# A change to a kernel

A Trainium2 kernel in raw Bass. Each change is traced through the code before it is run; then its result is given, and at the end why.

## The inputs

From the reference program:

~~~python
kernel_name = 'mk_conv_attn_hybrid_d4_conv_nhwc1024_r4_eb88f5'
~~~

The reference program's inputs, by name, type and shape:

~~~text
x: float32 [8, 16, 32, 256]
L0_conv_Wt: float32 [128, 256]
L0_conv_Wp: float32 [128, 256]
L0_conv_Wg: float32 [128, 256]
L0_conv_Ww: float32 [256, 128]
L0_conv_gamma: float32 [256]
L0_conv_beta: float32 [256]
L1_conv_Wt: float32 [128, 256]
L1_conv_Wp: float32 [128, 256]
L1_conv_Wg: float32 [128, 256]
L1_conv_Ww: float32 [256, 128]
L1_conv_gamma: float32 [256]
L1_conv_beta: float32 [256]
L2_attn_W_qkv: float32 [256, 384]
L2_attn_W_o: float32 [256, 256]
L2_ffn_proj_w: float32 [8, 256]
L2_ffn_proj_b: float32 [8]
L2_ffn_expert_bias: float32 [8]
L2_ffn_fc1_w: float32 [8, 512, 256]
L2_ffn_fc1_b: float32 [8, 512]
L2_ffn_fc2_w: float32 [8, 256, 512]
L2_ffn_fc2_b: float32 [8, 256]
L2_ffn_sh1_w: float32 [1024, 256]
L2_ffn_sh1_b: float32 [1024]
L2_ffn_sh2_w: float32 [256, 1024]
L2_ffn_sh2_b: float32 [256]
L3_attn_Wq: float32 [256, 256]
L3_attn_Wk: float32 [64, 256]
L3_attn_Wv: float32 [64, 256]
L3_attn_Wo: float32 [256, 256]
L3_attn_Wkc: float32 [4, 16]
L3_attn_Wg_slc: float32 [16, 256]
L3_attn_Wg_swa: float32 [16, 256]
L3_ffn_w1: float32 [8, 256, 1024]
L3_ffn_b1: float32 [8, 1024]
L3_ffn_w2: float32 [8, 1024, 256]
L3_ffn_b2: float32 [8, 256]
L3_ffn_gate_w: float32 [256, 8]
L3_ffn_gate_b: float32 [8]
L3_ffn_expert_biases: float32 [8]
~~~

## The kernel

This version passes the check below. Parts that the changes do not touch are left out, as marked.

~~~python
from contextlib import ExitStack
import numpy as np
import concourse.bass as bass
from concourse import mybir
F32 = mybir.dt.float32
F32R = mybir.dt.float32r
BF16 = mybir.dt.bfloat16
I32 = mybir.dt.int32
U32 = mybir.dt.uint32
ALU = mybir.AluOpType
ACT = mybir.ActivationFunctionType
AX = mybir.AxisListType
ds = bass.ds
P = 128
B, T, N, C = 8, 16, 32, 256
LAT = C // 2
S = T * N
TOK = B * S
KC = C // P
NT = TOK // P
TB = S // P
NH, NKV, HD = 16, 4, 16
GR = NH // NKV
# ... lines 24 to 32 left out
LN_EPS = 1e-5
# ... lines 34 to 60 left out
class Order:
    def __init__(self, engine, semaphore, base=0):
        self.engine, self.semaphore, self.base, self.n = engine, semaphore, base, 0
    def did(self, instruction):
        instruction.then_inc(self.semaphore, 1)
        self.n += 1
        return self.n
    def wait(self):
        self.engine.wait_ge(self.semaphore, self.base + self.n)
# ... lines 70 to 89 left out
    def sb(self, name, shape, dt, ctx=None):
        return (ctx or self.ctx).enter_context(self.nc.sbuf_tensor(name, shape, dt))
    def ps(self, name, shape, dt, ctx):
        return ctx.enter_context(self.nc.psum_tensor(name, shape, dt))
    def sem(self, name):
        semaphore = self.nc.alloc_semaphore(name=name)
        self.sems.append(semaphore)
        return semaphore
# ... lines 98 to 114 left out
    def start(self, sp):
        for to, source in self.pairs:
            sp.dma_start(to, source).then_inc(self.loaded, 16)
    def wait(self, engine):
        engine.wait_ge(self.loaded, 16 * len(self.pairs))
def load_tokens(net, ahead):
    nc = net.nc
    with ExitStack() as ctx:
# ... lines 123 to 130 left out
        with nc.Block() as block:
# ... lines 132 to 152 left out
            def _(act):
                with act.Fori(0, B // 2) as i:
                    for p in range(2):
                        act.wait_ge(turned_ready, i * 2 + p + 1)
                        act.activation(net.xT[:, 0, ds((i * 2 + p) * S, S)], turned[:, p, 0, :],
                                       ACT.Copy).then_inc(copied_a, 1)
# ... lines 159 to 165 left out
def inverse_root(s, dve, var, root, out, tmp, sqrt_asked, sqrt_done):
    s.wait()
    dve.tensor_copy(root, var).then_inc(sqrt_asked, 1)
# ... lines 169 to 195 left out
def conv_block(net, layer, to_tokens, weights, ahead=None):
    nc = net.nc
    n_ = f"L{layer}"
    with ExitStack() as ctx:
        sb = lambda name, shape, dt=F32: net.sb(f"{n_}_{name}", shape, dt, ctx)
        sem = lambda name: net.sem(f"{n_}_{name}")
# ... lines 202 to 214 left out
        mv = sb("mv", [P, KC, 2])
# ... lines 216 to 222 left out
        w_turned = sem("w_turned")
        w_ready = sem("w_ready")
# ... lines 225 to 249 left out
        mean, var, root, inv, scale, shift, tmp = (norm[:, j, :] for j in range(7))
        with nc.Block() as block:
# ... lines 252 to 256 left out
            def _(pe):
                weights.wait(pe)
# ... lines 259 to 264 left out
                last.then_inc(w_turned, 1)
                pe.wait_ge(w_ready, 2)
# ... lines 267 to 329 left out
                if to_tokens:
                    def turn(b, p, first):
                        pe.wait_ge(bn_done_a, b + 1)
                        pe.wait_ge(bn_done_v, b + 1)
                        if not first:
                            pe.wait_ge(bn_copied, b - 1)
                        dst = (ps_out, ps_s)[p]
                        for t in range(TB):
                            for c in range(KC):
                                last = pe.transpose(dst[:, t // 2, (t % 2) * C + c * P:(t % 2) * C + (c + 1) * P],
                                                    normed[p][:, c, t * P:(t + 1) * P], net.ident[:, :])
                        last.then_inc(bn_turned, 1)
# ... lines 342 to 347 left out
            def _(act):
                def fetch(b, p, first):
                    if not first:
                        act.wait_ge(projected, b * 3 - 3)
                    act.activation(xb_parts[p][0][:, :, :], net.xT[:, :, ds(b * S, S)], ACT.Copy).then_inc(xb_ready, 1)
                def copy_projections(b, p, first):
                    for j, (src, dst) in enumerate(((ps_theta, theta), (ps_phi, phi), (ps_g, g))):
# ... lines 355 to 357 left out
                        act.activation(dst[p][0][:], src[:], ACT.Copy).then_inc(proj_copied, 1)
                def copy_st(b, p):
                    act.wait_ge(st_ready, b + 1)
                    act.activation(st[p][0][:, :], ps_st[:, :], ACT.Copy).then_inc(st_copied, 1)
                def copy_mixed(b, p, first):
                    if not first:
                        act.wait_ge(st_ready, b - 1)
                    for kb in range(TB):
                        act.wait_ge(masked, b * TB + kb + 1)
                        act.activation(mixed[p][0][:, kb, :], mixed_full[p][:, kb, :], ACT.Copy).then_inc(mixed_high, 1)
# ... lines 368 to 373 left out
                act.wait_ge(w_ready, 2)
# ... lines 375 to 386 left out
                act.activation(root, root, ACT.Sqrt).then_inc(sqrt_done, 1)
                act.wait_ge(norm_ready, 1)
                if not to_tokens:
                    act.activation(net.xT[:, 0, :], net.xT[:, 0, :], ACT.Identity, bias=shift[:, 0:1],
                                   scale=scale[:, 0:1]).then_inc(bn_done_a, 1)
                else:
                    def norm0(b, p, first):
                        if not first:
                            act.wait_ge(bn_turned, b - 1)
                        act.activation(normed[p][:, 0, :], net.xT[:, 0, ds(b * S, S)], ACT.Identity,
                                       bias=shift[:, 0:1], scale=scale[:, 0:1]).then_inc(bn_done_a, 1)
                    def take(b, p):
                        act.wait_ge(bn_turned, b + 1)
                        act.activation(net.x[:, ds(b * TB, TB), :], (ps_out, ps_s)[p][:, :, :].rearrange(
                            "p b (t c) -> p (b t) c", c=C), ACT.Copy).then_inc(bn_copied, 1)
# ... lines 402 to 437 left out
            def _(dve):
                dve.wait_ge(w_turned, 1)
# ... lines 440 to 448 left out
                last.then_inc(w_ready, 2)
                weights.wait(dve)
# ... lines 451 to 512 left out
                dve.tensor_tensor(shift, affine[:, 1, :], tmp, ALU.subtract).then_inc(norm_ready, 1)
# ... lines 514 to 541 left out
def layer_norm(net, tag, ahead):
    nc = net.nc
    with ExitStack() as ctx:
        sb = lambda name, shape, dt=F32: net.sb(f"{tag}_{name}", shape, dt, ctx)
        sem = lambda name: net.sem(f"{tag}_{name}")
        mv = sb("mv", [P, NT, 2])
        var, root, rstd, tmp = (sb(n, [P, NT]) for n in ("var", "root", "rstd", "tmp"))
# ... lines 549 to 555 left out
        with nc.Block() as block:
            @block.vector
            def _(dve):
                for t in range(NT):
                    dve.bn_aggr(mv[:, t, :], net.stats[:, t, :]).then_inc(aggr_step, 1)
# ... lines 561 to 565 left out
                def normalise(b, p, first):
                    if not first:
                        dve.wait_ge(turned_ready, b - 1)
                    for t in range(TB):
                        last = dve.tensor_scalar(normed[p][:, t, :], net.x[:, ds(b * TB + t, 1), :],
                                                 mv[:, ds(b * TB + t, 1), 0], rstd[:, ds(b * TB + t, 1)],
                                                 ALU.subtract, ALU.mult)
                    last.then_inc(normed_ready, 1)
# ... lines 574 to 579 left out
            def _(pe):
                def turn(b, p, first):
                    pe.wait_ge(normed_ready, b + 1)
                    if not first:
                        pe.wait_ge(copied, b - 1)
                    for c in range(KC):
                        for t in range(TB):
                            last = pe.transpose(turned[:, p, c, t * P:(t + 1) * P],
                                                normed[p][:, t, c * P:(c + 1) * P], net.ident[:, :])
                    last.then_inc(turned_ready, 1)
# ... lines 590 to 595 left out
            def _(act):
                act.wait_ge(sqrt_asked, 1)
                act.activation(root[:, :], root[:, :], ACT.Sqrt).then_inc(sqrt_done, 1)
                with act.Fori(0, B // 2) as i:
                    for p in range(2):
                        act.wait_ge(turned_ready, i * 2 + p + 1)
                        act.activation(net.by_element[:, ds(i * 2 + p, 1), :, :], turned[:, ds(p, 1), :, :],
                                       ACT.Copy).then_inc(copied, 1)
# ... lines 604 to 621 left out
def project_plain(net, weights, ahead, scratch, values):
    nc = net.nc
    tag = "L2_qkv"
    KV = NKV * HD
    PAIRS = B // 2
    with ExitStack() as ctx:
        sb = lambda name, shape, dt=F32: net.sb(f"{tag}_{name}", shape, dt, ctx)
        sem = lambda name: net.sem(f"{tag}_{name}")
# ... lines 630 to 638 left out
        ps_turned = net.ps(f"{tag}_ps_turned", [P, TB, P], F32, ctx)
        w_ready = sem("w_ready")
        q_ready, q_high, q_rested, q_middle, q_low = (sem(f"q_{n}") for n in ("ready", "high", "rested", "middle", "low"))
        k_ready, k_high, k_rested, k_middle, k_low = (sem(f"k_{n}") for n in ("ready", "high", "rested", "middle", "low"))
        v_ready, v_copied, v_turned, values_ready = (sem(n) for n in ("v_ready", "v_copied", "v_turned", "values_ready"))
        q_written = [sem(f"q_written{p}") for p in range(2)]
        k_written = [sem(f"k_written{p}") for p in range(2)]
        with nc.Block() as block:
# ... lines 647 to 671 left out
            def _(pe):
                pe.wait_ge(w_ready, 1)
# ... lines 674 to 689 left out
                def turn(i):
                    pe.wait_ge(v_copied, i + 1)
                    if i:
                        pe.wait_ge(values_ready, i)
                    for t in range(TB):
                        last = pe.transpose(ps_turned[:, t, :], v_full[i % 2][:, t * P:(t + 1) * P], net.ident[:, :])
                    last.then_inc(v_turned, 1)
                for i in range(PAIRS):
# ... lines 698 to 703 left out
                    project_pair(i, ps_v, C + KV).then_inc(v_ready, 1)
                turn(PAIRS - 1)
            @block.scalar
            def _(act):
                def high_q(b):
# ... lines 709 to 711 left out
                    act.activation(q_parts[b % 2][:, :, 0, :], ps_q[b % 2][:, :, :], ACT.Copy).then_inc(q_high, 1)
                def middle_q(b):
                    act.wait_ge(q_rested, b + 1)
                    act.activation(q_parts[b % 2][:, :, 1, :], q_rest[b % 2][:, :, :], ACT.Copy).then_inc(q_middle, 1)
                for i in range(PAIRS):
# ... lines 717 to 720 left out
                    act.activation(k_parts[i % 2][:, 0, :], ps_k[:, :], ACT.Copy).then_inc(k_high, 1)
# ... lines 722 to 724 left out
                    act.activation(k_parts[i % 2][:, 1, :], k_rest[:, :], ACT.Copy).then_inc(k_middle, 1)
# ... lines 726 to 728 left out
                    act.activation(v_full[i % 2][:, :], ps_v[:, :], ACT.Copy).then_inc(v_copied, 1)
                    middle_q(2 * i + 1)
            @block.vector
            def _(dve):
                weights.wait(dve)
                plain = weights.plain
                for k in range(KC):
                    dve.tensor_copy(w[:, k, 0:C].rearrange("p (g d h) -> p g d h", g=NKV, h=GR),
                                    plain[:, k, 0:C].rearrange("p (g h d) -> p g d h", g=NKV, h=GR))
                dve.tensor_copy(w[:, :, C:], plain[:, :, C:]).then_inc(w_ready, 1)
# ... lines 739 to 748 left out
                def take_values(i):
                    dve.wait_ge(v_turned, i + 1)
                    dve.tensor_copy(values[:, 2 * i * NKV:2 * (i + 1) * NKV, :, :],
                                    ps_turned[:, :, :].rearrange("p t (u d) -> p u t d", d=HD)
                                    ).then_inc(values_ready, 1)
                for i in range(PAIRS):
                    rest_q(2 * i)
                    if i:
                        take_values(i - 1)
# ... lines 758 to 768 left out
                take_values(PAIRS - 1)
def project_rotary(net, source, weights, ahead, scratch, values, gates):
    nc = net.nc
    tag = "L3_qkv"
    KV = NKV * HD
    HALF = NKV * HD // 2
    VG = KV + 2 * NH
    FOURS = B // 4
    with ExitStack() as ctx:
        sb = lambda name, shape, dt=F32: net.sb(f"{tag}_{name}", shape, dt, ctx)
        sem = lambda name: net.sem(f"{tag}_{name}")
        w = sb("w", [P, KC, C + KV + VG])
        parts = [sb(f"parts{p}", [P, 3, 2, S], BF16) for p in range(3)]
        turned_by = [sb(f"turned_by{p}", [P, 2, S]) for p in range(2)]
        sines = sb("sines", [P, 2, S])
# ... lines 784 to 790 stand in the diff
        ps_turned = net.ps(f"{tag}_ps_turned", [P, TB, P], F32, ctx)
        ps_w = ps_q[1]
        mv = sb("mv", [P, NT, 2])
        var, root, rstd, tmp, shift = (sb(n, [P, NT]) for n in ("var", "root", "rstd", "tmp", "shift"))
        normed = [sb(f"normed{p}", [P, TB, C]) for p in range(2)]
        w_in, wg_in, rope = weights.w_in, weights.wg_in, weights.rope
        loaded = [sem(f"loaded{b}") for b in range(B)]
        rope_in = sem("rope_in")
        measured, pooled, step = sem("measured"), sem("pooled"), sem("step")
        root_asked, root_done, scaled = sem("root_asked"), sem("root_done"), sem("scaled")
        normed_ready, x_turned, x_copied = sem("normed_ready"), sem("x_turned"), sem("x_copied")
        w_turned, w_ready = sem("w_turned"), sem("w_ready")
        ready, vg_ready, vg_copied, vg_turned = (sem(n) for n in ("ready", "vg_ready", "vg_copied", "vg_turned"))
# ... lines 804 to 811 stand in the diff
        N_OF = len(order)
        DMAS = {n: 6 if isinstance(o, str) else 4 for n, o in enumerate(order)}
        def written_by(n):
# ... lines 815 to 830 stand in the diff
                for n, o in enumerate(order):
                    sp.wait_ge(low, n + 1)
                    src = parts[n % 3]
                    if isinstance(o, str):
                        at = 4 * int(o[1]) * KV
                        for a in range(3):
                            to = scratch["k"][a, at:at + 4 * KV, :].rearrange("(v c d) t -> c v d t", c=2, d=HD // 2)
                            for c in range(2):
                                sp.dma_start(to[c], src[:, a, c, :]).then_inc(written[n % 3], 16)
                    else:
                        for g in range(NKV):
                            sp.dma_start(scratch["q"][o * NKV + g, :, :].rearrange("(e r) t -> r e t", e=6),
# ... lines 843 to 846 left out
            def _(pe):
                weights.wait(pe)
                for k in range(KC):
                    for j in range(3):
                        pe.transpose(ps_w[:, k, j * P:(j + 1) * P], w_in[:, j, k * P:(k + 1) * P], net.ident[:, :])
                    last = pe.transpose(ps_w[:, k, 3 * P:3 * P + 2 * NH], wg_in[:, k * P:(k + 1) * P],
                                        net.ident[0:2 * NH, 0:2 * NH])
                last.then_inc(w_turned, 1)
                def turn_x(b):
                    pe.wait_ge(normed_ready, b + 1)
                    if b:
                        pe.wait_ge(x_copied, b)
                    for c in range(KC):
                        for t in range(TB):
                            last = pe.transpose(ps_x[:, c, t * P:(t + 1) * P],
                                                normed[b % 2][:, t, c * P:(c + 1) * P], net.ident[:, :])
                    last.then_inc(x_turned, 1)
                def project_k(i, n):
                    pe.wait_ge(x_copied, 4 * i + 4)
                    pe.wait_ge(sined, n - 1)
                    for c in range(2):
                        for k in range(KC):
                            for u in range(4):
                                b = 4 * i + u
                                last = pe.matmul(bank_of(n)[32 * u:32 * u + 32, c, :],
                                                 w[:, k, C + HALF * c:C + HALF * (c + 1)],
# ... lines 873 to 884 left out
                def project_vg(b):
                    if b:
                        pe.wait_ge(vg_copied, b)
                    for k in range(KC):
                        last = pe.matmul(ps_vg[:, :], w[:, k, C + KV:], net.channels(b)[:, k, :],
                                         start=k == 0, stop=k == KC - 1)
                    last.then_inc(vg_ready, 1)
                def turn(b):
# ... lines 893 to 916 stand in the diff
                def copy_vg(b):
                    act.wait_ge(vg_ready, b + 1)
# ... lines 919 to 929 stand in the diff
                        act.wait_ge(written[n % 3], written_by(n - 3))
                    act.activation(parts[n % 3][:, 0, :, :], turned_by[n % 2][:, :, :], ACT.Copy).then_inc(high, 1)
                def split_middle(n):
                    act.wait_ge(rested, n + 1)
# ... lines 934 to 942 stand in the diff
                        u = b * TB + t
                        last = act.activation(normed[b % 2][:, t, :], net.x[:, u, :], ACT.Identity,
                                              bias=shift[:, u:u + 1], scale=rstd[:, u:u + 1])
                    last.then_inc(normed_ready, 1)
                def copy_x(b):
                    act.wait_ge(x_turned, b + 1)
# ... lines 949 to 961 stand in the diff
                    if n:
                        split_middle(n - 1)
# ... lines 964 to 1004 stand in the diff
                    s.did(dve.tensor_tensor(t, t, v, ALU.mult))
                    s.wait()
                    s.did(dve.tensor_scalar(t, t, -0.5, 1.5, ALU.mult, ALU.add))
# ... lines 1008 to 1014 stand in the diff
                    at = 2 if isinstance(o, str) else 0
                    if isinstance(o, str):
                        dve.wait_ge(k_ready, int(o[1]) + 1)
                    else:
                        dve.wait_ge(ready, o + 1)
                    cosd, bank = turned_by[n % 2], bank_of(n)
# ... lines 1021 to 1033 left out
                    dve.wait_ge(high, n + 1)
                    if n >= 2:
                        dve.wait_ge(low, n - 1)
                    dve.tensor_tensor(rest[n % 2][:, :, :], turned_by[n % 2][:, :, :], parts[n % 3][:, 0, :, :],
                                      ALU.subtract).then_inc(rested, 1)
                def take_low(n):
                    dve.wait_ge(middle, n + 1)
                    dve.tensor_tensor(parts[n % 3][:, 2, :, :], rest[n % 2][:, :, :], parts[n % 3][:, 1, :, :],
                                      ALU.subtract).then_inc(low, 1)
                def take_values(b):
                    dve.wait_ge(vg_turned, b + 1)
                    dve.tensor_copy(values[:, b * NKV:(b + 1) * NKV, :, :],
# ... lines 1046 to 1077 stand in the diff
                    if n == 1:
                        invert(3)
                    if n:
                        take_rest(n - 1)
                    if not isinstance(o, str):
                        if o:
                            take_values(o - 1)
                        if o >= 2:
                            take_gates(o - 2)
                    if n:
                        take_low(n - 1)
                take_rest(N_OF - 1)
                take_values(B - 1)
                take_gates(B - 2)
                take_gates(B - 1)
                take_low(N_OF - 1)
def attention(net, layer, weights, scratch, values, gates):
    nc = net.nc
    tag = f"L{layer}_attn"
    U = B * NKV
    scale = float(HD) ** -0.5
    out = net.head_rows()
    order = [("A", 0), ("B", 0), ("A", 1), ("B", 1), ("C", 0), ("A", 2), ("B", 2), ("A", 3), ("B", 3), ("C", 2)]
    place = {("A", r): r for r in range(GR)} | {("B", r): GR + r for r in range(GR)} | {("C", 0): 8, ("C", 2): 9}
# ... lines 1102 to 1109 left out
    with ExitStack() as ctx:
        sb = lambda name, shape, dt=F32: net.sb(f"{tag}_{name}", shape, dt, ctx)
        sem = lambda name: net.sem(f"{tag}_{name}")
        q = [sb(f"q{j}", [P, GR, S], BF16) for j in range(4)]
# ... lines 1114 to 1118 left out
        top = [sb(f"top{j}", [P, GR, TB]) for j in range(2)]
        top_rows = [sb(f"top_rows{j}", [GR * TB, 2, P], BF16) for j in range(2)]
        oT = [sb(f"oT{j}", [P, S]) for j in range(2)]
        inv = sb("inv", [P, TB, GR])
# ... lines 1123 to 1126 left out
        ps_top = ps_o[0:GR * TB, 0, :]
# ... lines 1128 to 1145 left out
        with nc.Block() as block:
            @block.sync
            def _(sp):
                def load(u, j):
                    for at, n in ((0, 3), (3, 2), (5, 1)):
                        sp.dma_start(q[j][at * HD:(at + n) * HD, :, :],
                                     scratch["q"][ds(u, 1), 0:n * HD * GR, :].rearrange("u (p h) t -> (u p) h t", h=GR)
# ... lines 1153 to 1185 left out
            def _(pool):
# ... lines 1187 to 1190 left out
                def unit(u, j, first):
                    if not first:
                        pool.wait_ge(pv_done, u - 3)
                    pool.tensor_copy(v[j][:, :, 0:HD], values[:, ds(u, 1), :, :]).then_inc(v_ready, 1)
# ... lines 1195 to 1200 left out
                    keep_causal(pr[:, 8:10, :].rearrange("p c (r q) -> p (c r) q", r=2)[:, :, 0:P],
                                [[0, GR], [1, P]]).then_inc(probs_ready, 1)
# ... lines 1203 to 1302 left out
            def _(act):
                def exponentials(u, j, first):
                    if not first:
                        act.wait_ge(pv_done, u - 1)
                    for n, unit in enumerate(order):
                        act.wait_ge(t_scored, u * UN + n + 1)
                        act.activation(probs[j % 2][:, place[unit], :], ps_t[:, n % 2, :], ACT.Exp,
                                       scale=scale).then_inc(exped, 1)
                def copy_out(u, j, first):
# ... lines 1312 to 1314 left out
                    act.activation(oT[j % 2][:, :], ps_v[:, :], ACT.Copy).then_inc(oT_ready, 1)
# ... lines 1316 to 1328 left out
            def _(dve):
# ... lines 1330 to 1336 left out
                weights.wait(dve)
                dve.tensor_copy(causal16[:, :], weights.causal[:, :]).then_inc(const_ready, 1)
# ... lines 1339 to 1361 left out
                def normalise(u, j, first):
                    dve.wait_ge(o_turned, u + 1)
                    heads = ps_o[:, :, :].rearrange("p t (h c) -> p t h c", h=GR)
                    n = 2 if layer == 3 else 1
                    if not first:
                        dve.wait_ge(o_done, u)
                    dve.reciprocal(inv[:, :, :], heads[:, :, :, HD]).then_inc(inv_step, 1)
                    dve.wait_ge(inv_step, u * n + 1)
                    if layer == 3:
                        dve.tensor_tensor(inv[:, :, :], inv[:, :, :], gates[:, ds(u, 1), :, :].rearrange(
                            "p u t h -> p (u t) h"), ALU.mult).then_inc(inv_step, 1)
                        dve.wait_ge(inv_step, u * n + 2)
                    dve.tensor_tensor(out[:, ds(u - j, TB), j, :].rearrange("p t (h d) -> p t h d", h=GR),
                                      heads[:, :, :, 0:HD],
                                      inv[:, :, :].unsqueeze(3).to_broadcast([P, TB, GR, HD]),
                                      ALU.mult).then_inc(o_done, 1)
# ... lines 1378 to 1409 left out
def project_out(net, layer, weights, ahead, to_dram):
    nc = net.nc
    tag = f"L{layer}_wo"
    with ExitStack() as ctx:
        sb = lambda name, shape, dt=F32: net.sb(f"{tag}_{name}", shape, dt, ctx)
        sem = lambda name: net.sem(f"{tag}_{name}")
# ... lines 1416 to 1419 left out
        mv = sb("mv", [P, NT, 2])
        var, root, rstd, tmp = (sb(n, [P, NT]) for n in ("var", "root", "rstd", "tmp"))
# ... lines 1422 to 1425 left out
        w_turned, w_ready = sem("w_turned"), sem("w_ready")
        rows_turned, rows_copied = sem("rows_turned"), sem("rows_copied")
        projected, added, measured = sem("projected"), sem("added"), sem("measured")
        pooled, step = sem("pooled"), sem("step")
# ... lines 1430 to 1436 left out
        with nc.Block() as block:
# ... lines 1438 to 1447 left out
            def _(pe):
                if layer == 3:
# ... lines 1450 to 1453 left out
                    last.then_inc(w_turned, 1)
# ... lines 1455 to 1463 left out
                def project(b):
                    if layer == 3 and b == 0:
                        pe.wait_ge(w_ready, 1)
# ... lines 1467 to 1498 left out
            def _(act):
                def copy_rows(b):
# ... lines 1501 to 1503 left out
                    act.activation(rowsT[b % 2][:, :, :], ps_rows[:, :, :], ACT.Copy).then_inc(rows_copied, 1)
                def copy_normed(b):
                    act.wait_ge(normed_turned, b + 1)
                    act.activation(net.channels(b), turned_bank(b)[:, :, :], ACT.Copy).then_inc(normed_copied, 1)
                def take_root(i):
                    act.wait_ge(sqrt_asked, i + 1)
                    here = slice(i * 2 * TB, (i + 1) * 2 * TB)
                    act.activation(root[:, here], var[:, here], ACT.Sqrt).then_inc(sqrt_done, 1)
# ... lines 1512 to 1532 left out
            def _(dve):
                s = Order(dve, step)
                if layer == 3:
                    dve.wait_ge(w_turned, 1)
                    dve.tensor_copy(w[:, :, :], w_ps).then_inc(w_ready, 1)
# ... lines 1538 to 1541 left out
                def measure(b):
                    dve.wait_ge(added, b + 1)
                    token_stats(net, dve, b, measured)
                def ask_root(i):
                    dve.wait_ge(measured, (i + 1) * 2 * TB)
                    for t in range(i * 2 * TB, (i + 1) * 2 * TB):
                        dve.bn_aggr(mv[:, t, :], net.stats[:, t, :]).then_inc(pooled, 1)
                    dve.wait_ge(pooled, (i + 1) * 2 * TB)
                    here = slice(i * 2 * TB, (i + 1) * 2 * TB)
                    dve.tensor_scalar(var[:, here], mv[:, here, 1], LN_EPS, None, ALU.add).then_inc(sqrt_asked, 1)
                def invert(i):
                    here = slice(i * 2 * TB, (i + 1) * 2 * TB)
                    r, v, t = rstd[:, here], var[:, here], tmp[:, here]
                    dve.wait_ge(sqrt_done, i + 1)
                    s.did(dve.reciprocal(r, root[:, here]))
                    s.wait()
                    s.did(dve.tensor_tensor(t, r, r, ALU.mult))
                    s.wait()
                    s.did(dve.tensor_tensor(t, t, v, ALU.mult))
                    s.wait()
                    s.did(dve.tensor_scalar(t, t, -0.5, 1.5, ALU.mult, ALU.add))
                    s.wait()
                    s.did(dve.tensor_tensor(r, r, t, ALU.mult))
                    s.wait()
                def normalise(b):
                    if b >= 4:
                        dve.wait_ge(normed_turned, b - 3)
                        dve.wait_ge(stored[b % 4], 16)
                    for t in range(TB):
                        u = b * TB + t
                        last = dve.tensor_scalar(normed[b % 4][:, t, :], net.x[:, u, :], mv[:, u, 0:1],
                                                 rstd[:, u:u + 1], ALU.subtract, ALU.mult)
                    last.then_inc(normed_ready, 1)
# ... lines 1575 to 1612 left out
    ahead.before = ahead.tile("before", [P, P], dram["c_before"])
# ... lines 1614 to 1619 left out
def route(net, layer, constants, tables, early_loads=(), shared=None, roomy=None, rows=None, sums=None):
# ... lines 1621 to 1623 left out
    with ExitStack() as ctx:
        sb = lambda name, shape, dt=F32: net.sb(f"{tag}_{name}", shape, dt, ctx)
        sem = lambda name: net.sem(f"{tag}_{name}")
# ... lines 1627 to 1646 left out
        w_in, bias_z, bias_row, before = constants.w_in, constants.bias_z, constants.bias_row, constants.before
        expert_no, lane, dummy = constants.expert_no, constants.lane, constants.dummy
        z, sig, key, first, second, chosen, tmp, weights = (
            late(n, by_tile) for n in ("z", "sig", "key", "first", "second", "chosen", "tmp", "weights"))
        best, where_, total, slot, values, token1 = (
# ... lines 1652 to 1681 left out
        w_turned, w_ready = sem("w_turned"), sem("w_ready")
# ... lines 1683 to 1695 left out
        with nc.Block() as block:
# ... lines 1697 to 1714 left out
            def _(pe):
                constants.wait(pe)
                if layer == 2:
# ... lines 1718 to 1720 left out
                    last.then_inc(w_turned, 1)
                pe.wait_ge(w_ready, 1)
# ... lines 1723 to 1786 left out
            def _(act):
                for h in range(2):
                    act.wait_ge(z_ready, h + 1)
                    act.activation(z_rows[h], ps_wide[:, h, :], ACT.Copy).then_inc(z_copied, 1)
                act.wait_ge(z_in, 1)
                act.activation(sig[:, :, :], z[:, :, :], ACT.Exp, scale=-1.0).then_inc(exp_done, 1)
# ... lines 1793 to 1795 left out
            def _(dve):
# ... lines 1797 to 1800 left out
                if layer == 2:
                    dve.wait_ge(w_turned, 1)
# ... lines 1803 to 1806 left out
                dve.tensor_copy(w[:, :, 0:E], w_source).then_inc(w_ready, 1)
# ... lines 1808 to 2065 left out
        sb = lambda name, shape, dt=F32: net.sb(f"L2_roomy_{name}", shape, dt, ctx)
# ... lines 2067 to 2072 left out
        sem = lambda name: self.net.sem(f"L2_roomy_{name}")
# ... lines 2074 to 2103 left out
class SharedExpert:
# ... lines 2105 to 2107 left out
    def __init__(self, net, ctx, roomy):
        self.net = net
        sb = lambda name, shape, dt=F32: net.sb(f"L2_shared_{name}", shape, dt, ctx)
        sem = lambda name: net.sem(f"L2_shared_{name}")
        def pair(name, shape):
            return tuple(sb(f"{name}_{part}", shape, F32R) for part in ("high", "low"))
# ... lines 2114 to 2207 left out
    def activate(self, act):
# ... lines 2209 to 2215 left out
        for g, ((high, low), full) in enumerate(self.weight_groups()):
            act.wait_ge(self.turned, g + 1)
            act.activation(high, full, ACT.Copy).then_inc(self.w_high, 1)
        act.wait_ge(self.b1_in, 16)
        for n in range(self.STEPS):
# ... lines 2221 to 2229 left out
            act.activation(self.hidden_parts[r][0][:, :], self.full[r][:, :], ACT.Copy).then_inc(self.h_high, 1)
# ... lines 2231 to 2273 left out
        sb = lambda name, shape, dt=F32: net.sb(f"L3_staged_{name}", shape, dt, ctx)
# ... lines 2275 to 2286 left out
def staged_experts(net, rows, total, tables, staged):
# ... lines 2288 to 2296 left out
    with ExitStack() as ctx:
        sb = lambda name, shape, dt=F32: net.sb(f"{tag}_{name}", shape, dt, ctx)
        sem = lambda name: net.sem(f"{tag}_{name}")
        def pair(name, shape):
            return tuple(sb(f"{name}_{part}", shape, F32R) for part in ("high", "low"))
# ... lines 2302 to 2322 left out
        with nc.Block() as block:
# ... lines 2324 to 2363 left out
            def _(pe):
# ... lines 2365 to 2372 left out
                def turn_x(i):
                    if i:
                        pe.wait_ge(x_low, i)
                    for s in range(CH):
                        t = i * CH + s
                        pe.wait_ge(gathered[t % RING], 16 * (t // RING + 1))
                        for k in range(KC):
                            last = pe.transpose(ps_x[:, k, s * P:(s + 1) * P], token[t % RING][:, k * P:(k + 1) * P],
                                                net.ident[:, :])
                    last.then_inc(x_turned, 1)
# ... lines 2383 to 2416 left out
            def _(act):
                def split_w1(i):
# ... lines 2419 to 2423 left out
                    for k in range(KC):
                        act.activation(w1[p][0][:, k, :], staged.w1[p][:, k, :], ACT.Copy).then_inc(w1_high, 1)
                def split_w2(i):
# ... lines 2427 to 2431 left out
                    for k in range(KC):
                        at = slice(k * half, (k + 1) * half)
                        act.activation(w2[p][0][:, at, :], staged.w2[p][:, at, :], ACT.Copy).then_inc(w2_high, 1)
# ... lines 2435 to 2525 left out
def roomy_experts(net, rows, total, tables, roomy):
# ... lines 2527 to 2536 left out
    with ExitStack() as ctx:
        sb = lambda name, shape, dt=F32: net.sb(f"{tag}_{name}", shape, dt, ctx)
        sem = lambda name: net.sem(f"{tag}_{name}")
        def pair(name, shape):
            return tuple(sb(f"{name}_{part}", shape, F32R) for part in ("high", "low"))
# ... lines 2542 to 2551 left out
        ps_w = net.ps(f"{tag}_ps_w", [P, 512], F32, ctx)
# ... lines 2553 to 2558 left out
        w_turned, w_high, w_low = sem("w_turned"), sem("w_high"), sem("w_low")
# ... lines 2560 to 2573 left out
        with nc.Block() as block:
# ... lines 2575 to 2602 left out
            def _(pe):
# ... lines 2604 to 2624 left out
                def turn_x(i):
                    if i:
                        pe.wait_ge(x_low, i)
                    for s in range(CH):
                        t = i * CH + s
                        pe.wait_ge(gathered[t % RING], 16 * (t // RING + 1))
                        for k in range(KC):
                            last = pe.transpose(ps_x[:, k, s * P:(s + 1) * P], token[t % RING][:, k * P:(k + 1) * P],
                                                net.ident[:, :])
                    last.then_inc(x_turned, 1)
# ... lines 2635 to 2756 left out
def layer_block(net, layer, total, source=None):
# ... lines 2758 to 2761 left out
    with ExitStack() as ctx:
# ... lines 2763 to 2767 left out
        with ExitStack() as early:
            net.hold_elements(tag, early)
            to_out = out_weights(net, layer, early)
            with ExitStack() as attended:
                values = net.sb(f"L{layer}_values", [P, B * NKV, TB, HD], F32, attended)
# ... lines 2773 to 2795 left out
def build(nc, dram, out):
    with ExitStack() as ctx:
        net = Net(nc, ctx, dram)
        conv_layers(net)
        total = nc.dram_tensor("L2_moe_total", (TOK + DUMMY_ROWS[2], C), F32).ap()
# ... lines 2801 to 2815 left out
~~~

## The check

Each version is built for the chip and then run in the instruction-level simulator with its race detector on. The run must end, and the outputs must be finite and agree with the reference within bounds. A version can fail by a data race, a semaphore race, a deadlock, NaN or inf, wrong values, a read of memory that it has not written, or a refusal by the build. The simulator fills memory that was never written with NaN and refuses most reads of bytes that still belong to an earlier tile.

## Change 1, to the kernel above

~~~diff
--- before.py
+++ after.py
@@ -784,7 +784,6 @@
         rest = [sb(f"rest{p}", [P, 2, S]) for p in range(2)]
         vg_full = [sb(f"vg_full{p}", [VG, S]) for p in range(2)]
         gate_e = sb("gate_e", [P, TB, 2 * NH])
-        gate_s = sb("gate_s", [P, TB, 2 * NH])
         ps_q = [net.ps(f"{tag}_ps_q{p}", [P, 2, S], F32, ctx) for p in range(2)]
         ps_x = net.ps(f"{tag}_ps_x", [P, KC, S], F32, ctx)
         ps_vg = net.ps(f"{tag}_ps_vg", [VG, S], F32, ctx)
@@ -804,8 +803,8 @@
         k_ready = sem("k_ready")
         cosines, sined, rotated, high, rested, middle, low = (
             sem(n) for n in ("cosines", "sined", "rotated", "high", "rested", "middle", "low"))
-        values_ready, gate_exp, gate_step, gates_done = (
-            sem(n) for n in ("values_ready", "gate_exp", "gate_step", "gates_done"))
+        values_ready, gate_open, gates_done = (
+            sem(n) for n in ("values_ready", "gate_open", "gates_done"))
         written = [sem(f"written{p}") for p in range(3)]
         order = [0, 1, 2, 3, "k0", 4, 5, 6, "k1", 7]
         AHEAD = 2
@@ -815,16 +814,18 @@
             return 16 * sum(DMAS[m] for m in range(n % 3, n + 1, 3))
         def bank_of(n):
             return ps_q[n % 2]
-        def pair(i):
-            return slice(i * 2 * TB, (i + 1) * 2 * TB)
+        groups = [(0, 1), (1, 3), (3, 5), (5, 8)]
+        def tiles(i):
+            return slice(groups[i][0] * TB, groups[i][1] * TB)
         with nc.Block() as block:
             @block.sync
             def _(sp):
-                weights.start(sp)
                 rows = source.rearrange("(u p) c -> p u c", p=P)
                 for b in range(B):
                     sp.dma_start(net.x[:, b * TB:(b + 1) * TB, :], rows[:, b * TB:(b + 1) * TB, :]
                                  ).then_inc(loaded[b], 16)
+                    if b == 0:
+                        weights.start(sp)
                     if b == B // 2 - 1:
                         sp.dma_start(rope[:, :, :], net.dram["c_rope"]).then_inc(rope_in, 16)
                 ahead.start(sp)
@@ -893,24 +894,25 @@
                     pe.wait_ge(vg_copied, b + 1)
                     if b:
                         pe.wait_ge(values_ready, b)
-                        pe.wait_ge(gate_exp, b)
+                        pe.wait_ge(gate_open, b)
                     for t in range(TB):
                         last = pe.transpose(ps_turned[:, t, 0:VG], vg_full[b % 2][:, t * P:(t + 1) * P],
                                             net.ident[0:VG, 0:VG])
                     last.then_inc(vg_turned, 1)
                 turn_x(0)
-                turn_x(1)
                 pe.wait_ge(w_ready, 1)
                 for n, o in enumerate(order):
                     if isinstance(o, str):
                         project_k(int(o[1]), n)
                     else:
                         project_q(o, n)
+                        if n == 0:
+                            turn_x(1)
                         project_vg(o)
-                        if o:
-                            turn(o - 1)
                     if n + AHEAD < B:
                         turn_x(n + AHEAD)
+                    if not isinstance(o, str) and o:
+                        turn(o - 1)
                 turn(B - 1)
             @block.scalar
             def _(act):
@@ -919,11 +921,11 @@
                     if b >= 2:
                         act.wait_ge(vg_turned, b - 1)
                     act.activation(vg_full[b % 2][:, :], ps_vg[:, :], ACT.Copy).then_inc(vg_copied, 1)
-                def exp_gates(b):
-                    act.wait_ge(values_ready, b + 1)
+                def open_gates(b):
+                    act.wait_ge(vg_turned, b + 1)
                     if b:
                         act.wait_ge(gates_done, b)
-                    act.activation(gate_e[:, :, :], ps_turned[:, :, KV:VG], ACT.Exp, scale=-1.0).then_inc(gate_exp, 1)
+                    act.activation(gate_e[:, :, :], ps_turned[:, :, KV:VG], ACT.Sigmoid).then_inc(gate_open, 1)
                 def split_high(n):
                     act.wait_ge(rotated, 2 * n + 2)
                     if n >= 3:
@@ -934,9 +936,9 @@
                     act.activation(parts[n % 3][:, 1, :, :], rest[n % 2][:, :, :], ACT.Copy).then_inc(middle, 1)
                 def take_root(i):
                     act.wait_ge(root_asked, i + 1)
-                    act.activation(root[:, pair(i)], var[:, pair(i)], ACT.Sqrt).then_inc(root_done, 1)
+                    act.activation(root[:, tiles(i)], var[:, tiles(i)], ACT.Sqrt).then_inc(root_done, 1)
                 def normalise(b):
-                    act.wait_ge(scaled, b // 2 + 1)
+                    act.wait_ge(scaled, next(i for i, g in enumerate(groups) if b < g[1]) + 1)
                     if b >= 2:
                         act.wait_ge(x_turned, b - 1)
                     for t in range(TB):
@@ -949,13 +951,12 @@
                     act.activation(net.channels(b), ps_x[:, :, :], ACT.Copy).then_inc(x_copied, 1)
                 take_root(0)
                 normalise(0)
-                normalise(1)
                 take_root(1)
                 copy_x(0)
+                normalise(1)
+                take_root(2)
                 normalise(2)
-                take_root(2)
                 copy_x(1)
-                normalise(3)
                 for n, o in enumerate(order):
                     if not isinstance(o, str):
                         copy_vg(o)
@@ -964,41 +965,42 @@
                     if n + AHEAD < B:
                         copy_x(n + AHEAD)
                     split_high(n)
-                    if n + AHEAD + 2 < B:
-                        normalise(n + AHEAD + 2)
+                    if not isinstance(o, str) and o:
+                        open_gates(o - 1)
+                    if n + AHEAD + 1 < B:
+                        normalise(n + AHEAD + 1)
                     if n == 0:
                         take_root(3)
-                    if not isinstance(o, str) and o:
-                        exp_gates(o - 1)
-                exp_gates(B - 1)
+                open_gates(B - 1)
                 split_middle(N_OF - 1)
             @block.vector
             def _(dve):
-                dve.wait_ge(w_turned, 1)
-                for k in range(KC):
-                    for c in range(2):
-                        dve.tensor_copy(
-                            w[:, k, c * P:(c + 1) * P].rearrange("p (g d h) -> p g d h", g=NKV, h=GR),
-                            ps_w[:, k, 0:C].rearrange("p (g h c d) -> p c g d h", g=NKV, h=GR, c=2)[:, c])
-                        dve.tensor_copy(
-                            w[:, k, C + HALF * c:C + HALF * (c + 1)].rearrange("p (g d) -> p g d", g=NKV),
-                            ps_w[:, k, C:C + KV].rearrange("p (g c d) -> p c g d", g=NKV, c=2)[:, c])
-                dve.tensor_copy(w[:, :, C + KV:], ps_w[:, :, C + KV:C + KV + VG]).then_inc(w_ready, 1)
+                def take_weights():
+                    dve.wait_ge(w_turned, 1)
+                    for k in range(KC):
+                        for c in range(2):
+                            dve.tensor_copy(
+                                w[:, k, c * P:(c + 1) * P].rearrange("p (g d h) -> p g d h", g=NKV, h=GR),
+                                ps_w[:, k, 0:C].rearrange("p (g h c d) -> p c g d h", g=NKV, h=GR, c=2)[:, c])
+                            dve.tensor_copy(
+                                w[:, k, C + HALF * c:C + HALF * (c + 1)].rearrange("p (g d) -> p g d", g=NKV),
+                                ps_w[:, k, C:C + KV].rearrange("p (g c d) -> p c g d", g=NKV, c=2)[:, c])
+                    dve.tensor_copy(w[:, :, C + KV:], ps_w[:, :, C + KV:C + KV + VG]).then_inc(w_ready, 1)
                 s = Order(dve, step)
                 def measure(b):
                     dve.wait_ge(loaded[b], 16)
                     token_stats(net, dve, b, measured)
                 def ask_root(i):
-                    dve.wait_ge(measured, (i + 1) * 2 * TB)
-                    for t in range(i * 2 * TB, (i + 1) * 2 * TB):
+                    dve.wait_ge(measured, groups[i][1] * TB)
+                    for t in range(groups[i][0] * TB, groups[i][1] * TB):
                         dve.bn_aggr(mv[:, t, :], net.stats[:, t, :]).then_inc(pooled, 1)
-                    dve.wait_ge(pooled, (i + 1) * 2 * TB)
-                    dve.tensor_scalar(var[:, pair(i)], mv[:, pair(i), 1], LN_EPS, None, ALU.add
+                    dve.wait_ge(pooled, groups[i][1] * TB)
+                    dve.tensor_scalar(var[:, tiles(i)], mv[:, tiles(i), 1], LN_EPS, None, ALU.add
                                       ).then_inc(root_asked, 1)
                 def invert(i):
-                    r, v, t = rstd[:, pair(i)], var[:, pair(i)], tmp[:, pair(i)]
+                    r, v, t = rstd[:, tiles(i)], var[:, tiles(i)], tmp[:, tiles(i)]
                     dve.wait_ge(root_done, i + 1)
-                    s.did(dve.reciprocal(r, root[:, pair(i)]))
+                    s.did(dve.reciprocal(r, root[:, tiles(i)]))
                     s.wait()
                     s.did(dve.tensor_tensor(t, r, r, ALU.mult))
                     s.wait()
@@ -1008,7 +1010,7 @@
                     s.wait()
                     s.did(dve.tensor_tensor(r, r, t, ALU.mult))
                     s.wait()
-                    dve.scalar_tensor_tensor(shift[:, pair(i)], mv[:, pair(i), 0], -1.0, r, ALU.mult, ALU.mult
+                    dve.scalar_tensor_tensor(shift[:, tiles(i)], mv[:, tiles(i), 0], -1.0, r, ALU.mult, ALU.mult
                                              ).then_inc(scaled, 1)
                 def rotate(n):
                     o = order[n]
@@ -1046,32 +1048,28 @@
                                     ps_turned[:, :, 0:KV].rearrange("p t (g d) -> p g t d", g=NKV)
                                     ).then_inc(values_ready, 1)
                 def take_gates(b):
-                    dve.wait_ge(gate_exp, b + 1)
-                    g = Order(dve, gate_step, b * 2)
-                    g.did(dve.tensor_scalar(gate_s[:, :, :], gate_e[:, :, :], 1.0, None, ALU.add))
-                    g.wait()
-                    g.did(dve.reciprocal(gate_s[:, :, :], gate_s[:, :, :]))
-                    g.wait()
+                    dve.wait_ge(gate_open, b + 1)
                     dve.tensor_tensor(gates[:, b * NKV:(b + 1) * NKV, :, :],
-                                      gate_s[:, :, 0:NH].rearrange("p t (g h) -> p g t h", g=NKV),
-                                      gate_s[:, :, NH:2 * NH].rearrange("p t (g h) -> p g t h", g=NKV),
+                                      gate_e[:, :, 0:NH].rearrange("p t (g h) -> p g t h", g=NKV),
+                                      gate_e[:, :, NH:2 * NH].rearrange("p t (g h) -> p g t h", g=NKV),
                                       ALU.add).then_inc(gates_done, 1)
                 measure(0)
+                ask_root(0)
                 measure(1)
-                ask_root(0)
+                invert(0)
                 measure(2)
-                invert(0)
+                ask_root(1)
+                take_weights()
+                invert(1)
                 measure(3)
-                ask_root(1)
                 measure(4)
-                invert(1)
-                measure(5)
                 ask_root(2)
                 invert(2)
                 dve.wait_ge(rope_in, 16)
                 for n, o in enumerate(order):
                     rotate(n)
                     if n == 0:
+                        measure(5)
                         measure(6)
                         measure(7)
                         ask_root(3)
~~~

### Trace

1. Inventory, in diff order.
- `gate_s` goes, freeing SBUF.
- `gate_exp` and `gate_step` go, and `gate_open` arrives.
- `pair(i)` becomes `tiles(i)` over `groups = [(0, 1), (1, 3), (3, 5), (5, 8)]`.
- The weight DMAs are issued after the first load of `net.x`.
- PE: `turn` waits `gate_open`, `turn_x(1)` moves behind `project_q(0, 0)`, and `turn(o - 1)` moves behind `turn_x(n + AHEAD)`.
- ACT: `open_gates` waits `vg_turned`, not `values_ready`, and computes Sigmoid from `ps_turned` into `gate_e`. The `take_root`, `normalise` and `copy_x` calls are reordered.
- DVE: `take_weights` is moved later, the measure/ask/invert sequence is regrouped, `take_gates` becomes one add, and `measure(5)` moves into n=0.

2. Group counts. TB = 512/128 = 4, so `tiles` gives 0:4, 4:12, 12:20 and 20:32, which cover NT=32 without overlap. `ask_root` waits `measured` for 4, 12, 20 and 32. The measures issued before each call are b=0, b=0..2, b=0..4 and b=0..7, so each count is reachable on the old scale of TB per b. `pooled` reaches the same totals from one `bn_aggr` per tile. `normalise(b)` waits `scaled` at 1,2,2,3,3,4,4,4 for b=0..7, the group holding each b. No tile is read before its `rstd` and `shift`.

3. Is the prologue live? DVE runs `ask_root(0)`. ACT `take_root(0)` meets `root_asked` 1. `invert(0)` gives `scaled` 1, and `normalise(0)` gives `normed_ready` 1. DVE then runs `ask_root(1)` and stops in `take_weights` on `w_turned`. PE raises that from its opening transposes, which need only the weight DMAs, so there is no cycle. ACT `take_root(1)` gets `root_asked` 2, and `copy_x(0)` gets `x_turned` 1 from PE `turn_x(0)`. `invert(1)` lets `normalise(1)` run. `take_root(2)` waits for `ask_root(2)`, which follows `measure(4)` on DVE and needs nothing further from ACT.

4. `copy_x(1)` stands before ACT's loop and waits `x_turned` 2. That comes from PE `turn_x(1)` at n=0, behind `project_q(0, 0)`. The printed body of that helper is missing. Its natural inputs, `x_copied` 1 and `w_ready` 1, are both met by then. `turn_x(1)` needs `normed_ready` 2 and `x_copied` 1, also met. ACT then reaches `copy_vg(0)`, served by `project_vg(0)` next on PE.

5. First trips. At n=0 PE `turn_x(2)` needs `normed_ready` 3 and `x_copied` 2, both from the prologue. ACT does `copy_x(2)`, then `split_high(0)` on `rotated` 2, `normalise(3)` on `scaled` 3, and `take_root(3)` on `root_asked` 4. DVE supplies that after `rotate(0)` and measures 5, 6 and 7. At n=1 PE `turn_x(3)` needs `normed_ready` 4 and `x_copied` 3, both present, then `turn(0)` runs. DVE `invert(3)` has `root_done` 4, and ACT `open_gates(0)` gets `vg_turned` 1.

6. Middle trip, n=5, o=4. PE `turn_x(7)` needs `normed_ready` 8, since `normalise(7)` ran at n=4, and `x_copied` 7, since `copy_x(6)` ran at n=4. `turn(3)` needs `vg_copied` 4, `values_ready` 3 and `gate_open` 3, all from o=3. ACT `copy_vg(4)` needs `vg_turned` 3. `open_gates(3)` needs `vg_turned` 4 and `gates_done` 3. DVE gives the latter through `take_gates(2)`, after `take_values(3)`. Progress holds.

7. Last trip, n=9, o=7. `open_gates(6)` needs `gates_done` 6, from `take_gates(5)`. After the loop `turn(7)` needs `values_ready` 7 and `gate_open` 7. `open_gates(7)` needs `gates_done` 7, from `take_gates(6)`, which itself waits only `gate_open` 7. `split_middle(9)` follows, and `take_low(9)` last meets `middle` 10. A deadlock does not appear in the printed order.

8. Reused buffers.
- `normed[b % 2]`: `normalise(b)` waits `x_turned` b-1, so `turn_x(b-2)` is finished.
- `ps_x`: `turn_x(b)` waits `x_copied` b.
- `vg_full`: `copy_vg(b)` waits `vg_turned` b-1.
- `gate_e`: the Sigmoid write waits `gates_done` b, and its reader waits `gate_open` b+1.
- `ps_w` is `ps_q[1]`, first rewritten at n=1, behind PE's `w_ready` wait that closes the later `take_weights`.

9. Values. Old code formed 1/(1+exp(-x)) for both halves and added them. Sigmoid of x is the same quantity, and the single add keeps both slices. The ScalarE page lists Sigmoid as an ACTIVATE function. The new operands of the add are SBUF slices of one tensor starting in the same partition.

10. Who may read `ps_turned` at once? It is `[P, TB, P]` F32, so 4·128·4 = 2048 bytes per partition, one whole bank. DVE's `take_values(b)` waits `vg_turned` b+1 and reads columns 0:KV. ACT's `open_gates(b)` now has `act.wait_ge(vg_turned, b + 1)` and reads columns KV:VG. One PE increment releases both. Before, `act.wait_ge(values_ready, b + 1)` put ACT behind DVE's read.

11. Does another wait restore an order? For b=0, `open_gates(0)` at n=1 follows `split_high(1)`, which waits `rotated` 4 from `rotate(1)`. DVE issues `take_values(0)` after `rotate(1)`, `invert(3)` and `take_rest(0)`, so nothing places it before ACT. For b=3, ACT waits `gates_done` 3, which comes from `take_gates(2)`, issued behind `take_values(3)`. That is a same-queue order on a strict FIFO engine.

12. Step 11's b=3 case needs widening. `gates_done` b is raised by `take_gates(b-1)`, which at trip o=b+1 follows `take_values(o-1)` = `take_values(b)`. So for b from 1 to 6 DVE's read precedes ACT's. For b=7 the tail has `take_values(7)` and then `take_gates(6)`, which raises `gates_done` 7, so it is ordered too. Only b=0 skips the wait, because of `if b:`. There ACT and DVE have no order in either direction: `take_values(0)` waits nothing from `open_gates(0)`. `take_rest(0)` waits only `high` 1.

13. Is overlap at b=0 realistic? After `rotate(1)` DVE does the small `invert(3)` operations and `take_rest(0)` over 1024 elements. ACT does `split_high(1)` over 1024 elements and then `open_gates(0)`. Both may arrive near together, or both may be released by `turn(0)`. The PSUM page names reads against reads by ScalarE and VectorE, even on disjoint columns of one bank and quadrant, as a collision. Partitions are all 128 here, so the quadrants coincide.

14. Weighing. Counts, liveness, buffer reuse and the sigmoid identity hold. One fault is open: the unordered ACT and DVE reads of the `ps_turned` bank for b=0, opened by replacing the `values_ready` wait. It depends on the detector treating two reads of one bank as a conflict, and possibly on timing. The forecast is a PSUM bank conflict at the first gate opening, with a pass as the alternative if only accesses involving a write are reported.

Verdict before the run: it fails with a data race (chance of passing: 42 in 100).

### Result

The version failed with a data race.

~~~text
PsumBankConflict: PSUM bank conflict (core 0): Activation READ(L3_qkv_ps_turned) and the earlier DVE READ(L3_qkv_ps_turned) both use PSUM bank 7, partitions 0-31, and nothing orders them: the earlier instruction is DVE instruction #1838 and engine Activation is only synchronized with DVE instructions through #1837.
Prior Instruction I-14684 : DVE TensorCopy wait:S[L3_qkv_vg_turned]>=1 out=[dt.float32@L3_values_set:[[2048, 128], [1, 256]]] in=[dt.float32@L3_qkv_ps_turned_set:[[512, 128], [16, 4], [128, 4], [1, 16]]]  update:S[L3_qkv_values_ready]++1
Current Instruction I-14408 : ACT Activation wait:S[L3_qkv_vg_turned]>=1 out=[dt.float32@L3_qkv_gate_e_set:[[128, 128], [1, 128]]] in=[dt.float32@L3_qkv_ps_turned_set+64:[[512, 128], [128, 4], [1, 32]], 0, 1, 0] func=ActivationFunctionType.Sigmoid  update:S[L3_qkv_gate_open]++1
~~~

## Trying a fix

Steps 10 to 12 found this: I-14408 is `open_gates(0)` and I-14684 is `take_values(0)`, both waiting `vg_turned` 1 on bank 7. The DVE read is #1838, and Activation knows DVE only through #1837. The repair restores `values_ready` b + 1.

~~~diff
--- before.py
+++ after.py
@@ -923,5 +923,5 @@
                     act.activation(vg_full[b % 2][:, :], ps_vg[:, :], ACT.Copy).then_inc(vg_copied, 1)
                 def open_gates(b):
-                    act.wait_ge(vg_turned, b + 1)
+                    act.wait_ge(values_ready, b + 1)
                     if b:
                         act.wait_ge(gates_done, b)
~~~

`take_values(b)` raises `values_ready` after its read, so every Sigmoid read follows it, and that read itself follows `vg_turned`. The new risk is a cycle at n=1: `take_values(0)` needs `rotate(1)`, `root_done` 4, `high` 1 and `turn(0)`, none of which waits for `open_gates(0)`. Later trips already had this order through `gates_done`. A second fault hidden behind the first, in the regrouped prologue or left-out lines, is the main doubt. Chance of passing: 88 in 100.

The patched version passed the check.

The patched version passes, which confirms the missing order; it was not run on a chip. The patch cures the fault. It takes back one line of the change: the Sigmoid read again waits for DVE's copy, which only b = 0 needed, since `gates_done` already gives that order for b from 1 to 7. A wait for `values_ready` 1 in an `else` to `if b:` would also do by the code, though not run.

## Why change 1 failed

The rule, stated by the message and by the Trainium skill's PSUM page, is that two engines' accesses to one bank and quadrant must be ordered, reads included. Before the change, `act.wait_ge(values_ready, b + 1)` gave that order at every b.

The page measured wrong data and an error for overlapping ScalarE and VectorE reads, so on a chip these reads, where they overlap, would be expected to raise that error and return wrong data (not run).

The trace in hindsight. The forecast was right. Steps 10 to 12 decided it.

Step 13 is wrong in its timing where it sets "After `rotate(1)` DVE does the small `invert(3)` operations and `take_rest(0)`" beside "ACT does `split_high(1)`", as if the two ran together. At n = 1 ACT issues `split_middle(0)` before `split_high(1)`, and it waits `rested` 1, so `split_high(1)` starts only after `take_rest(0)` has finished. Step 11 also omits that nearer link, though its conclusion for b = 0 stands, since `take_values(0)` comes after `take_rest(0)`.

Step 4 rested on the left-out body of `project_q`. The first result settles step 14's doubt: the checker reports two unordered reads. The patched version's pass shows that no second fault which the check can see was hidden behind this one.

To carry over. When a wait on another reader's semaphore is replaced by a wait on the producer, check whether both engines now read one PSUM bank and quadrant unordered, and test the first trip separately wherever a guard such as `if b:` skips the remaining link.
